# A change to a kernel

A Trainium2 kernel in raw Bass. Each change is traced through the code before it is run; then its result is given, and at the end why.

## The inputs

From the reference program:

~~~python
kernel_name = 'mk_flamingo_gated_d1_seqx_r4_d4fdd2'
~~~

The reference program's inputs, by name, type and shape:

~~~text
x: float32 [1, 2048, 256]
ctx_1024: float32 [1, 1601, 256]
g_xattn: float32 [1]
g_ffn: float32 [1]
L0_ffn_gate_w: float32 [256, 8]
L0_ffn_gate_b: float32 [8]
L0_ffn_expert_w: float32 [8, 256, 512]
L0_ffn_expert_b: float32 [8, 512]
L0_ffn_out_w: float32 [512, 256]
L0_ffn_out_b: float32 [256]
~~~

## The kernel

This version passes the check below. Parts that the changes do not touch are left out, as marked.

~~~python
from contextlib import ExitStack
import concourse.bass as bass
from concourse import mybir
ALU = mybir.AluOpType
ACT = mybir.ActivationFunctionType
F32 = mybir.dt.float32
F16 = mybir.dt.float16
I32 = mybir.dt.int32
AX_X = mybir.AxisListType.X
P = 128
BANK = 512
LN2 = 0.6931471805599453
PROB_SHIFT = 10 * LN2
CTX_SCALE = 2.0 ** 16
C_UNSCALE = 2.0 ** -16
W_SCALE = 2.0 ** 8
M_SCALE = 2.0 ** -8
OUT_UNSCALE = 2.0 ** -8
EPS = 1e-5
def bass_flamingo_gated_block(
    nc: bass.Bass,
    x: bass.AP,
# ... lines 23 to 33 left out
):
    _, T, D = x.shape
    S = ctx_rows.shape[1]
    NE, H, _ = expert_wt.shape
    O = out_w.shape[1]
    NT = T // P
    NS = -(-S // P)
    NF = S // P
    REST = S - NF * P
    SPARE = P - REST
    LEFT = REST - SPARE
    KD = D // P
    KH = H // P
    NC = T // BANK
    WS = 2
    NU = NE * KD
    WU = 4
    XG = 4
    NX = NT // XG
    POOL_T = T - BANK
    NSL = NT + NE - 1
    ROW = D + 3
    R_RS, R_NMR, R_ID = D, D + 1, D + 2
    ID_BITS = 3
    GROUP = 8
    WORDS = -(-NSL // GROUP)
    NOBODY = 1 << 20
    REGION = P + T
    EMPTY0 = NE * REGION
    assert 0 < LEFT and REST + LEFT <= P
    assert KD == 2 and NC == 4 and NS == NF + 1 and NF % 2 == 0 and D == O == 256 and NE == 1 << ID_BITS
    def below(i, n):
        return isinstance(i, int) and i < n
    with ExitStack() as stack:
        def sb(name, shape, dt):
            return stack.enter_context(nc.sbuf_tensor(name, shape, dt))
        def sem(name):
            return stack.enter_context(nc.semaphore(name))
# ... lines 72 to 77 left out
        wT = prob[:, :, :].rearrange("p b t -> p (b t)").bitcast(F16)[:, 0:WU * 2 * KH * P].rearrange(
            "p (u s c d) -> p u s c d", u=WU, s=2, c=KH)
        yT_hi = sb("yT_hi", [P, KD, T], F16)
        yT_lo = sb("yT_lo", [P, KD, T], F16)
        fold_hi, fold_lo = yT_hi, yT_lo
        cT_hi = sb("cT_hi", [P, NS, D], F16)
        cT_lo = sb("cT_lo", [P, NS, D], F16)
        ctxn_hi, ctxn_lo = cT_hi, cT_lo
        p_hi = sb("p_hi", [P, NS, T], F16)
        p_lo = sb("p_lo", [P, NS, T], F16)
        ow = p_lo[:, NF, :].bitcast(F32).rearrange("p (c o) -> p c o", c=KH)
        wT_late = [p[:, NF - KH:NF, :] for p in (p_hi, p_lo)]
        srt = p_lo[:, :, :].rearrange("p j t -> p (j t)")[:, 0:NSL * ROW * 2].bitcast(F32).rearrange("p (s w) -> p s w", w=ROW)
        srt_id = p_lo[:, :, :].rearrange("p j t -> p (j t)")[:, 0:NSL * ROW * 2].bitcast(I32).rearrange("p (s w) -> p s w", w=ROW)
        bias2 = p_hi[0:2, 0, 0:NE * O]
        assert NSL * ROW * 2 <= (NF - KH) * T and NU - WU <= NT and NU == NT
        stage = sb("stage", [P, KD * S], F32)
        ctxT = stage[:, :].rearrange("p (k s) -> p k s", k=KD)
        ew = stage[:, 0:WS * KH * D].rearrange("p (w c d) -> p w c d", w=WS, c=KH)
        late = ctx[:, :, :].rearrange("p j d -> p (j d)")
        y2 = late[:, 0:4 * D].rearrange("p (b d) -> p b d", b=4)
        y2T = late[:, 4 * D:8 * D].bitcast(F16).rearrange("p (b s k t) -> p b s k t", b=4, s=2, k=KD)
        bias_f = late[0:NE, 8 * D:9 * D]
        bias_hl = late[0:NE, 9 * D:10 * D].bitcast(F16).rearrange("e (s o) -> e s o", s=2)
        rest = 10 * D
        full = late[:, rest:rest + NE * NT].rearrange("p (e n) -> p e n", e=NE)
        before = late[:, rest + NE * NT:rest + NE * (NT + NE)].rearrange("p (e f) -> p e f", e=NE)
        rest += NE * (NT + NE)
        ended, begun, where = [late[:, rest + n * NSL * NE:rest + (n + 1) * NSL * NE].rearrange("p (s e) -> p s e", e=NE)
                               for n in range(3)]
        empty = sb("empty", [P, ROW], F32)
        empty_id = empty[:, :].bitcast(I32)[:, R_ID:R_ID + 1]
        ow_hi = sb("ow_hi", [P, KH, O], F16)
        ow_lo = sb("ow_lo", [P, KH, O], F16)
        eb = sb("eb", [P, KH, NE], F32)
        eb_hi = sb("eb_hi", [P, KH, NE], F16)
        eb_lo = sb("eb_lo", [P, KH, NE], F16)
        ob = sb("ob", [NE, O], F32)
        gw = sb("gw", [P, KD, NE], F32)
        gw_hi = sb("gw_hi", [P, KD, NE], F16)
        gw_lo = sb("gw_lo", [P, KD, NE], F16)
        gb = sb("gb", [P, NE], F32)
        gates = sb("gates", [P, 2], F32)
        tgates = sb("tgates", [P, 2], F32)
        gscale = sb("gscale", [P, 3], F32)
        ctxn_rest = sb("ctxn_rest", [P, D], F16)
        ctxn = sb("ctxn", [P, D], F32)
        ident = sb("ident", [P, P], F32)
        ones16 = sb("ones16", [P, P], F16)
        lower16 = sb("lower16", [P, P], F16)
        desc = sb("desc", [P, NE], F32)
        count_i = sb("count_i", [P, NSL], I32)
        first_i = sb("first_i", [P, NE], I32)
        where_i = sb("where_i", [P, NSL, NE], I32)
        first = sb("first", [P, NE], F32)
        where0 = sb("where0", [P, NSL, NE], F32)
        id_unit = sb("id_unit", [P, WORDS, GROUP], F32)
        slots = sb("slots", [P, NSL], F32)
        thr = sb("thr", [P, NT], F32)
        earlier = sb("earlier", [P, NE, NE], F32)
        eps = sb("eps", [P, 1], F32)
        spare = sb("spare", [P, 2], F32)
        held = sb("held", [P, 1], F32)
        stat6 = sb("stat6", [P, NT, 6], F32)
        stat2 = sb("stat2", [P, NT, 2], F32)
        sd = sb("sd", [P, NT], F32)
        rs = sb("rs", [P, NT], F32)
        newt = sb("newt", [P, NT], F32)
        nmr = sb("nmr", [P, NT], F32)
        cmax = sb("cmax", [P, NC], F32)
        smax = sb("smax", [P, NS], F32)
        nbias = sb("nbias", [P, NS], F32)
        zsum = sb("zsum", [P, NS], F32)
        rz = sb("rz", [P, NS], F32)
        bstat6 = sb("bstat6", [P, 2, 6], F32)
        bstat2 = sb("bstat2", [P, 2, 2], F32)
        bsd = sb("bsd", [P, 2], F32)
        lg = sb("lg", [P, NE], F32)
        lmax = sb("lmax", [P, 1], F32)
        wsel = sb("wsel", [P, NE], F32)
        wmax = sb("wmax", [P, 1], F32)
        onehot = sb("onehot", [P, NT, NE], F16)
        seen = sb("seen", [P, NT + 1, NE], F16)
        placing = sb("placing", [P, NE], F32)
        place = sb("place", [P, NT], I32)
        tiles = sb("tiles", [P, NE], F32)
        start = sb("start", [P, NE], F32)
        end = sb("end", [P, NE], F32)
        slot_f = sb("slot_f", [P, NSL], F32)
        slot_id = sb("slot_id", [P, WORDS, GROUP], F32)
        slot_ids = sb("slot_ids", [P, WORDS], I32)
        end_row = sb("end_row", [P, NE], F32)
        slot_row = sb("slot_row", [P, NSL], I32)
        ps = stack.enter_context(nc.psum_tensor("ps", [P, 8, BANK], F32))
        C_BANKS, FOLD_BANKS, T_BANKS, G_BANK, R_BANK, BIAS_BANK = (7, 5), (2, 3, 4, 7), (6, 0), 1, 0, 4
        logits_ps = ps[:, G_BANK, 0:NE]
        rank_ps = ps[:, R_BANK, 0:NE]
        count_ps = ps[:, G_BANK, NE:2 * NE]
        sorted_rows = nc.dram_tensor("sorted_rows", [NE * REGION + P, ROW], F32, kind="Internal").ap()
        def sems(text):
            return [sem(name) for name in text.split()]
        x_first = sem("x_first")
        x_loaded = [sem(f"x_loaded{g}") for g in range(NX)]
        ctxT_loaded = [sem(f"ctxT_loaded{g}") for g in range(3)]
        ew_loaded = [sem(f"ew_loaded{w}") for w in range(WS)]
        slot_loaded = [sem(f"slot_loaded{s}") for s in range(NSL)]
        ctx_loaded, small_loaded, ow_loaded, bias_loaded, bias_spread = sems(
            "ctx_loaded small_loaded ow_loaded bias_loaded bias_spread")
        sorted_out, padded, out_stored = sems("sorted_out padded out_stored")
        ident_zeroed, eps_ready, ident_ready, consts_ready, empty_ready, iota_done = sems(
            "ident_zeroed eps_ready ident_ready consts_ready empty_ready iota_done")
        stat6_done, stat2_done, sd_ready, rs_done, nmr_done, y_act, y_pool = sems(
            "stat6_done stat2_done sd_ready rs_done nmr_done y_act y_pool")
        tr_ready, tr_hi_done, tr_lo_done, cT_hi_done, cT_ready = sems(
            "tr_ready tr_hi_done tr_lo_done cT_hi_done cT_ready")
        tanh_done, gscale_ready, w_scaled, w_hi_done, w_ready = sems("tanh_done gscale_ready w_scaled w_hi_done w_ready")
        chunk_ready, cmax_done = sems("chunk_ready cmax_done")
        scores_ready, smax_done, nbias_ready, exp_done, p_hi_ready, p_lo_ready, p_lo_pool_ready = sems(
            "scores_ready smax_done nbias_ready exp_done p_hi_ready p_lo_ready p_lo_pool_ready")
        rz_ready, ctxn_done, ctxn_hi_done, ctxn_ready = sems("rz_ready ctxn_done ctxn_hi_done ctxn_ready")
        bias_acc, bias_step, rest_ready = sems("bias_acc bias_step rest_ready")
        wT_scaled, wT_hi_done, wT_lo_done, fold_ready, fold_hi_done, fold_lo_done = sems(
            "wT_scaled wT_hi_done wT_lo_done fold_ready fold_hi_done fold_lo_done")
        c_ready, x1_done, b6_done, b2_done, bsd_ready, brs_done, bnmr_ready = sems(
            "c_ready x1_done b6_done b2_done bsd_ready brs_done bnmr_ready")
        y2_ready, y2T_ready, y2T_hi_done, y2T_lo_done = sems("y2_ready y2T_ready y2T_hi_done y2T_lo_done")
        logits_ready, lg_done, lmax_done, wsel_done, wmax_done, onehot_ready, seen_ready = sems(
            "logits_ready lg_done lmax_done wsel_done wmax_done onehot_ready seen_ready")
        rank_ready, place_added, place_masked, place_ready = sems("rank_ready place_added place_masked place_ready")
        counts_ready, route_step, slot_ids_ready, slot_row_ready = sems(
            "counts_ready route_step slot_ids_ready slot_row_ready")
        z_act, z_dve, zT_ready, zT_hi_done, zT_lo_done, o_ready, o_done = sems(
            "z_act z_dve zT_ready zT_hi_done zT_lo_done o_ready o_done")
        x_view = x.rearrange("a (p i) d -> p (a i) d", i=NT)
        out_rows = out.rearrange("a t d -> (a t) d")
        ctx_full = ctx_rows[:, 0:NF * P, :].rearrange("a (j p) d -> p (a j) d", p=P)
        ctx_rest = ctx_rows[0, NF * P:S, :]
        ctxT_view = ctx_cols.rearrange("(k p) s -> p k s", p=P)
        CT_CUTS = (0, 2 * P, 8 * P, S)
        def group_io(n):
            src = ps[:, 6 + n % 2, :].rearrange("p (k c) -> p k c", k=KD)
            return src, [t[:, :, 2 * n * P:2 * (n + 1) * P] for t in (yT_hi, yT_lo)]
        NG = NT // 2
        def weights(n, part):
            return wT[:, n, part, :, :] if below(n, WU) else wT_late[part][:, :, bass.ds((n - WU) * P, P)]
        block = stack.enter_context(nc.Block())
        @block.sync
        def _(sp):
            sp.dma_start(xt[:, 0:2, :], x_view[:, 0:2, :]).then_inc(x_first, 16)
            sp.dma_start(xt[:, 2:XG, :], x_view[:, 2:XG, :]).then_inc(x_loaded[0], 16)
            for g in range(1, NX):
                sp.dma_start(xt[:, XG * g:XG * (g + 1), :], x_view[:, XG * g:XG * (g + 1), :]).then_inc(x_loaded[g], 16)
            for g in range(1, 3):
                a, b = CT_CUTS[g:g + 2]
                sp.dma_start(ctxT[:, :, a:b], ctxT_view[:, :, a:b]).then_inc(ctxT_loaded[g], 16)
            sp.dma_start(gates[:, 0:1], g_xattn.rearrange("(a b) -> a b", a=1).broadcast_to([P, 1])).then_inc(small_loaded, 16)
            sp.dma_start(gates[:, 1:2], g_ffn.rearrange("(a b) -> a b", a=1).broadcast_to([P, 1])).then_inc(small_loaded, 16)
            sp.dma_start(gw[:, :, :], gate_w.rearrange("(k p) e -> p k e", p=P)).then_inc(small_loaded, 16)
            sp.dma_start(gb[:, :], gate_b.rearrange("(a e) -> a e", a=1).broadcast_to([P, NE])).then_inc(small_loaded, 16)
            sp.dma_start(eb[:, :, :], expert_bt.rearrange("(c p) e -> p c e", p=P)).then_inc(small_loaded, 16)
            sp.dma_start(ow, out_w.rearrange("(c p) o -> p c o", p=P)).then_inc(ow_loaded, 16)
            sp.dma_start(ctx[:, 0:NF, :], ctx_full).then_inc(ctx_loaded, 16)
            sp.dma_start(ctx[0:REST, NF, :], ctx_rest).then_inc(ctx_loaded, 16)
            sp.dma_start(ob[:, :], out_b.rearrange("(a o) -> a o", a=1).broadcast_to([NE, O])).then_inc(bias_loaded, 16)
            sp.wait_ge(cT_ready, NS)
            def load_expert(e):
                sp.dma_start(ew[:, e % WS, :, :], expert_wt[e].rearrange("(c p) d -> p c d", p=P)).then_inc(ew_loaded[e % WS], 16)
            for e in range(WS):
                load_expert(e)
            sp.wait_ge(p_hi_ready, NS)
            sp.wait_ge(w_ready, KH)
            sp.dma_start(p_hi[REST:P, NF, :], p_hi[0:SPARE, NF, :]).then_inc(rest_ready, 16)
            sp.dma_start(p_lo[REST:REST + LEFT, NF, :], p_hi[SPARE:REST, NF, :]).then_inc(rest_ready, 16)
            sp.wait_ge(ctxn_ready, NS)
            sp.dma_start(ctxn_hi[REST:P, NF, :], ctxn_lo[0:SPARE, NF, :]).then_inc(rest_ready, 16)
            sp.dma_start(ctxn_rest[0:REST, :], ctxn_hi[0:REST, NF, :]).then_inc(rest_ready, 16)
            sp.dma_start(ctxn_rest[REST:REST + LEFT, :], ctxn_lo[SPARE:REST, NF, :]).then_inc(rest_ready, 16)
            for e in range(WS, NE):
                sp.wait_ge(wT_lo_done, KD * (e - WS + 1))
                load_expert(e)
            sp.wait_ge(empty_ready, 2)
            for e in range(NE + 1):
                sp.dma_start(sorted_rows[e * REGION:e * REGION + P, :], empty[:, :]).then_inc(padded, 16)
            sp.wait_ge(bias_step, 4)
            sp.wait_ge(c_ready, NT)
            for h in range(2):
                sp.dma_start(bias2[h:h + 1, :].rearrange("a (e o) -> a e o", e=NE),
                             bias_hl[:, h, :]).then_inc(bias_spread, 16)
            sp.wait_ge(slot_row_ready, 1)
            sp.wait_ge(sorted_out, 16 * NT)
            sp.wait_ge(padded, 16 * (NE + 1))
            for s in range(NSL):
                row = nc.sync.value_load(slot_row[0:1, s:s + 1], min_val=0, max_val=EMPTY0)
                sp.dma_start(srt[:, s, :], sorted_rows[bass.ds(row, P), :]).then_inc(slot_loaded[s], 16)
            sp.wait_ge(out_stored, 16 * NSL)
        @block.gpsimd
        def _(pool):
# ... lines 275 to 279 left out
            def split_columns(j, r):
                hi, lo = [t[:, j, :].rearrange("p (k c) -> p k c", k=KD)[:, :, 0:r] for t in (cT_hi, cT_lo)]
                src = ctxT[:, :, j * P:j * P + r]
                nc.gpsimd.tensor_copy(hi, src).then_inc(cT_hi_done, 1)
                pool.wait_ge(cT_hi_done, j + 1)
                nc.gpsimd.tensor_tensor(lo, src, hi, ALU.subtract).then_inc(cT_ready, 1)
            def norm_tiles(g):
                pool.wait_ge(nmr_done, g + 1)
                for i in range(XG * g + 2, XG * (g + 1)):
                    nc.gpsimd.tensor_scalar(ynorm[:, i, :], xt[:, i, :], rs[:, i:i + 1], nmr[:, i:i + 1],
                                            ALU.mult, ALU.add).then_inc(y_pool, 1)
# ... lines 291 to 303 left out
            def normalise_context(j, b, r):
                hi = ctxn_hi[0:r, bass.ds(j, 1), :].rearrange("p a d -> p (a d)")
                lo = ctxn_lo[0:r, bass.ds(j, 1), :].rearrange("p a d -> p (a d)")
                pool.wait_ge(ctxn_done, j + 1)
                nc.gpsimd.tensor_copy(hi, ctxn[0:r, :]).then_inc(ctxn_hi_done, 1)
                pool.wait_ge(ctxn_hi_done, j + 1)
                nc.gpsimd.tensor_tensor(lo, ctxn[0:r, :], hi, ALU.subtract).then_inc(ctxn_ready, 1)
                pool.wait_ge(p_hi_ready, j + 1)
                nc.gpsimd.tensor_tensor(p_lo[0:r, bass.ds(j, 1), POOL_T:T].rearrange("p a t -> p (a t)"), prob[0:r, b, POOL_T:T],
                                        p_hi[0:r, bass.ds(j, 1), POOL_T:T].rearrange("p a t -> p (a t)"),
                                        ALU.subtract).then_inc(p_lo_pool_ready, 1)
# ... lines 315 to 340 left out
            def split_weight(n, whole, hi, lo):
                nc.gpsimd.tensor_scalar(whole, whole, W_SCALE, None, ALU.mult).then_inc(w_scaled, 1)
                pool.wait_ge(w_scaled, n + 1)
                nc.gpsimd.tensor_copy(hi, whole).then_inc(w_hi_done, 1)
                pool.wait_ge(w_hi_done, n + 1)
                nc.gpsimd.tensor_tensor(lo, whole, hi, ALU.subtract).then_inc(w_ready, 1)
            def split_out_w(c):
                split_weight(c, ow[:, c, :], ow_hi[:, c, :], ow_lo[:, c, :])
# ... lines 349 to 373 left out
            def weight_low(n):
                unit = ew[:, n // KD % WS, :, n % KD * P:(n % KD + 1) * P]
                pool.wait_ge(wT_hi_done, n + 1)
                nc.gpsimd.tensor_scalar(unit, unit, W_SCALE, None, ALU.mult).then_inc(wT_scaled, 1)
                pool.wait_ge(wT_scaled, n + 1)
                nc.gpsimd.tensor_tensor(weights(n, 1), unit, weights(n, 0), ALU.subtract).then_inc(wT_lo_done, 1)
            def scatter(i):
                pool.wait_ge(place_ready, i + 1)
                pool.wait_ge(bnmr_ready, i + 1)
                nc.gpsimd.indirect_dma_start(sorted_rows, bass.IndirectOffsetOnAxis(ap=place[:, i:i + 1], axis=0),
                                             xr[:, i, :], None).then_inc(sorted_out, 16)
            for n in range(NU):
                weight_low(n)
                if n >= 3:
# ... lines 388 to 390 left out
            for s in range(NSL):
                pool.wait_ge(o_done, s + 1)
                nc.gpsimd.indirect_dma_start(out_rows, bass.IndirectOffsetOnAxis(ap=srt_id[:, s, R_ID:R_ID + 1], axis=0),
                                             srt[:, s, 0:D], None, bounds_check=T - 1, oob_is_err=False).then_inc(out_stored, 16)
        @block.scalar
        def _(act):
# ... lines 397 to 399 left out
            def root(g):
                act.wait_ge(stat2_done, XG * (g + 1))
                nc.scalar.activation(sd[:, XG * g:XG * (g + 1)], stat2[:, XG * g:XG * (g + 1), 1], ACT.Sqrt,
                                     bias=eps[:, 0:1]).then_inc(sd_ready, 1)
            def norm_tiles(g):
                act.wait_ge(nmr_done, g + 1)
                for i in range(XG * g, XG * g + 2):
                    nc.scalar.activation(ynorm[:, i, :], xt[:, i, :], ACT.Identity, bias=nmr[:, i:i + 1],
                                         scale=rs[:, i:i + 1]).then_inc(y_act, 1)
            def group_high(n):
                src, (hi, _) = group_io(n)
                act.wait_ge(tr_ready, n + 1)
                nc.scalar.activation(hi, src, ACT.Copy).then_inc(tr_hi_done, 1)
# ... lines 413 to 424 left out
            def softmax(j, b, r):
                act.wait_ge(nbias_ready, j + 1)
                if not below(j, 2):
                    act.wait_ge(p_lo_ready, j - 1)
                    act.wait_ge(p_lo_pool_ready, j - 1)
                nc.scalar.activation(prob[0:r, b, :], ps[0:r, 4 * b:4 * b + 4, :].rearrange("p a c -> p (a c)"), ACT.Exp,
                                     bias=nbias[0:r, bass.ds(j, 1)], accum_out=zsum[0:r, bass.ds(j, 1)]).then_inc(exp_done, 1)
                act.wait_ge(exp_done, j + 1)
                nc.scalar.activation(p_hi[0:r, bass.ds(j, 1), :].rearrange("p a t -> p (a t)"), prob[0:r, b, :],
                                     ACT.Copy).then_inc(p_hi_ready, 1)
# ... lines 435 to 442 left out
            def weight_high(n, slot, k, uses):
                act.wait_ge(ew_loaded[slot], 16 * uses)
                if not below(n, WU):
                    act.wait_ge(c_ready, n - WU + 1)
                nc.scalar.activation(weights(n, 0), ew[:, slot, :, k * P:(k + 1) * P], ACT.Copy,
                                     scale=W_SCALE).then_inc(wT_hi_done, 1)
            def fold_hi_copy(n):
                e, k = n // KD, n % KD
                act.wait_ge(fold_ready, n + 1)
                nc.scalar.activation(fold_hi[:, k, e * O:(e + 1) * O], ps[:, FOLD_BANKS[n % 4], 0:O], ACT.Copy,
                                     scale=gscale[:, 1:2]).then_inc(fold_hi_done, 1)
            def y2T_out(i, b):
                act.wait_ge(y2T_ready, i + 1)
                if not below(i, 2):
                    act.wait_ge(logits_ready, i - 1)
                nc.scalar.activation(y2T[:, b, 0, :, :], ps[:, T_BANKS[0], 0:D].rearrange("p (k t) -> p k t", k=KD),
                                     ACT.Copy).then_inc(y2T_hi_done, 1)
            def norm2(i, b):
                act.wait_ge(b2_done, i + 1)
                nc.scalar.activation(bsd[:, b:b + 1], bstat2[:, b, 1:2], ACT.Sqrt, bias=eps[:, 0:1]).then_inc(bsd_ready, 1)
                act.wait_ge(bnmr_ready, i + 1)
                if not below(i, 2):
                    act.wait_ge(y2T_ready, i - 1)
                row = xr[:, bass.ds(i, 1), :].rearrange("p a d -> p (a d)")
                nc.scalar.activation(y2[:, b, :], row[:, 0:D], ACT.Identity, bias=row[:, R_NMR:R_NMR + 1],
                                     scale=row[:, R_RS:R_RS + 1]).then_inc(y2_ready, 1)
            def slot_norm(s):
                act.wait_ge(slot_loaded[s], 16)
                if s >= 4:
                    act.wait_ge(zT_ready, s - 3)
                nc.scalar.activation(y2[:, s % 4, :], srt[:, s, 0:D], ACT.Identity, bias=srt[:, s, R_NMR:R_NMR + 1],
                                     scale=srt[:, s, R_RS:R_RS + 1]).then_inc(z_act, 1)
            def slot_hi(s):
                act.wait_ge(zT_ready, s + 1)
                if s >= 4:
                    act.wait_ge(o_ready, s - 3)
                nc.scalar.activation(y2T[:, s % 4, 0, :, :], ps[:, T_BANKS[s % 2], 0:D].rearrange("p (k t) -> p k t", k=KD),
                                     ACT.Copy).then_inc(zT_hi_done, 1)
            act.wait_ge(ctxn_done, NS)
            act.wait_ge(p_lo_ready, NS)
            act.wait_ge(p_lo_pool_ready, NS)
            def step(s, u):
                y2T_out(s - 1, 1 - u)
                norm2(s, u)
# ... lines 487 to 502 left out
            y2T_out(NT - 1, 1)
            for n in range(3, NU - 2):
                fold_hi_copy(n)
                if 11 <= n < 13:
                    slot_norm(2 * (n - 11))
            slot_hi(0)
            slot_hi(1)
            fold_hi_copy(NU - 2)
            fold_hi_copy(NU - 1)
            slot_norm(4)
            for s in range(2, NSL):
                slot_hi(s)
                if s % 2 == 0 and s + 4 < NSL:
                    slot_norm(s + 4)
        @block.vector
        def _(dve):
            def aggregate(g):
                dve.wait_ge(stat6_done, XG * (g + 1))
                for i in range(XG * g, XG * (g + 1)):
                    nc.vector.bn_aggr(stat2[:, i, :], stat6[:, i, :]).then_inc(stat2_done, 1)
# ... lines 523 to 525 left out
                def statistic(h):
                    if g + 1 < NX:
                        i = XG * (g + 1) + h
                        nc.vector.bn_stats(stat6[:, i, :], xt[:, i, :]).then_inc(stat6_done, 1)
# ... lines 530 to 551 left out
            def group_low(n):
                src, (hi, lo) = group_io(n)
                dve.wait_ge(tr_hi_done, n + 1)
                nc.vector.tensor_tensor(lo, src, hi, ALU.subtract).then_inc(tr_lo_done, 1)
# ... lines 556 to 566 left out
            def chunk_max(c):
                dve.wait_ge(chunk_ready, c + 1)
                nc.vector.tensor_reduce(cmax[:, c:c + 1], ps[:, c, :], AX_X, ALU.max).then_inc(cmax_done, 1)
            chunk_max(0)
            chunk_max(1)
# ... lines 572 to 582 left out
            def row_max(j, b, r):
                dve.wait_ge(scores_ready, j)
                c = bass.ds(j, 1)
                nc.vector.tensor_reduce(smax[0:r, c], ps[0:r, 4 * b:4 * b + 4, :].rearrange("p a c -> p (a c)"), AX_X,
                                        ALU.max).then_inc(smax_done, 1)
                dve.wait_ge(smax_done, j + 1)
                nc.vector.tensor_scalar(nbias[0:r, c], smax[0:r, c], -1.0, PROB_SHIFT, ALU.mult, ALU.add).then_inc(nbias_ready, 1)
            def split_prob(j, b, r):
                c = bass.ds(j, 1)
                dve.wait_ge(exp_done, j + 1)
                nc.vector.reciprocal(rz[0:r, c], zsum[0:r, c]).then_inc(rz_ready, 1)
                dve.wait_ge(rz_ready, j + 1)
                if not below(j, 1):
                    dve.wait_ge(ctxn_ready, j)
                nc.vector.tensor_scalar(ctxn[0:r, :], ctx[0:r, c, :].rearrange("p a d -> p (a d)"), rz[0:r, c],
                                        gscale[0:r, 0:1], ALU.mult, ALU.mult).then_inc(ctxn_done, 1)
                dve.wait_ge(p_hi_ready, j + 1)
                nc.vector.tensor_tensor(p_lo[0:r, c, 0:POOL_T].rearrange("p a t -> p (a t)"), prob[0:r, b, 0:POOL_T],
                                        p_hi[0:r, c, 0:POOL_T].rearrange("p a t -> p (a t)"), ALU.subtract).then_inc(p_lo_ready, 1)
# ... lines 602 to 614 left out
            def fold_lo_part(n):
                e, k = n // KD, n % KD
                dve.wait_ge(fold_hi_done, n + 1)
                w = slice(e * O, (e + 1) * O)
                nc.vector.scalar_tensor_tensor(out=fold_lo[:, k, w], in0=ps[:, FOLD_BANKS[n % 4], 0:O], scalar=gscale[:, 1:2],
                                               in1=fold_hi[:, k, w], op0=ALU.mult, op1=ALU.subtract).then_inc(fold_lo_done, 1)
            def folded_bias():
                dve.wait_ge(ctxn_done, NS)
                dve.wait_ge(bias_acc, 1)
                dve.wait_ge(bias_loaded, 16)
                nc.vector.scalar_tensor_tensor(out=bias_f, in0=ps[0:NE, BIAS_BANK, 0:O], scalar=C_UNSCALE, in1=ob[:, :],
                                               op0=ALU.mult, op1=ALU.add).then_inc(bias_step, 1)
                dve.wait_ge(bias_step, 1)
                nc.vector.tensor_scalar(bias_f, bias_f, gscale[0:NE, 2:3], None, ALU.mult).then_inc(bias_step, 1)
                dve.wait_ge(bias_step, 2)
                nc.vector.tensor_copy(bias_hl[:, 0, :], bias_f).then_inc(bias_step, 1)
                dve.wait_ge(bias_step, 3)
                nc.vector.tensor_tensor(bias_hl[:, 1, :], bias_f, bias_hl[:, 0, :], ALU.subtract).then_inc(bias_step, 1)
            def choose(i):
                last = not below(i, 1)
                dve.wait_ge(logits_ready, i + 1)
                nc.vector.tensor_tensor(lg[:, :], logits_ps, gb[:, :], ALU.add).then_inc(lg_done, 1)
                if last:
                    place_add(i - 1)
                dve.wait_ge(lg_done, i + 1)
                nc.vector.tensor_reduce(lmax[:, :], lg[:, :], AX_X, ALU.max).then_inc(lmax_done, 1)
                if last:
                    place_mask(i - 1)
                dve.wait_ge(lmax_done, i + 1)
                nc.vector.scalar_tensor_tensor(out=wsel[:, :], in0=lg[:, :], scalar=lmax[:, 0:1], in1=desc[:, :],
                                               op0=ALU.is_equal, op1=ALU.mult).then_inc(wsel_done, 1)
                if last:
                    place_sum(i - 1)
                dve.wait_ge(wsel_done, i + 1)
                nc.vector.tensor_reduce(wmax[:, :], wsel[:, :], AX_X, ALU.max).then_inc(wmax_done, 1)
                dve.wait_ge(wmax_done, i + 1)
                nc.vector.tensor_scalar(onehot[:, bass.ds(i, 1), :].rearrange("p a e -> p (a e)"), wsel[:, :], wmax[:, 0:1],
                                        None, ALU.is_equal).then_inc(onehot_ready, 1)
                dve.wait_ge(onehot_ready, i + 1)
                nc.vector.tensor_tensor(seen[:, bass.ds(i + 1, 1), :], seen[:, bass.ds(i, 1), :], onehot[:, bass.ds(i, 1), :],
                                        ALU.add).then_inc(seen_ready, 1)
            def place_add(i):
                dve.wait_ge(rank_ready, i + 1)
                nc.vector.tensor_tensor(placing[:, :], rank_ps, first[:, :], ALU.add).then_inc(place_added, 1)
            def place_mask(i):
                dve.wait_ge(place_added, i + 1)
                nc.vector.tensor_tensor(placing[:, :], placing[:, :], onehot[:, bass.ds(i, 1), :].rearrange("p a e -> p (a e)"),
                                        ALU.mult).then_inc(place_masked, 1)
            def place_sum(i):
                dve.wait_ge(place_masked, i + 1)
                with nc.allow_low_precision(reason="small whole numbers"):
                    nc.vector.tensor_reduce(place[:, bass.ds(i, 1)], placing[:, :], AX_X, ALU.add).then_inc(place_ready, 1)
            def residual(i, b):
                row = xr[:, bass.ds(i, 1), :].rearrange("p a d -> p (a d)")
                dve.wait_ge(c_ready, i + 1)
                nc.vector.scalar_tensor_tensor(out=row[:, 0:D], in0=ps[:, C_BANKS[b], 0:D], scalar=C_UNSCALE, in1=row[:, 0:D],
                                               op0=ALU.mult, op1=ALU.add).then_inc(x1_done, 1)
                dve.wait_ge(x1_done, i + 1)
                nc.vector.memset(held[:, :], 0.0)
                nc.vector.bn_stats(bstat6[:, b, :], row[:, 0:D]).then_inc(b6_done, 1)
                dve.wait_ge(b6_done, i + 1)
                nc.vector.memset(held[:, :], 0.0)
                nc.vector.bn_aggr(bstat2[:, b, :], bstat6[:, b, :]).then_inc(b2_done, 1)
            def residual_scale(i, b):
                row = xr[:, bass.ds(i, 1), :].rearrange("p a d -> p (a d)")
                dve.wait_ge(bsd_ready, i + 1)
                nc.vector.reciprocal(row[:, R_RS:R_RS + 1], bsd[:, b:b + 1]).then_inc(brs_done, 1)
                dve.wait_ge(brs_done, i + 1)
                nc.vector.scalar_tensor_tensor(out=row[:, R_NMR:R_NMR + 1], in0=bstat2[:, b, 0:1], scalar=-1.0,
                                               in1=row[:, R_RS:R_RS + 1], op0=ALU.mult, op1=ALU.mult).then_inc(bnmr_ready, 1)
            def y2T_low(i, b):
                dve.wait_ge(y2T_hi_done, i + 1)
                nc.vector.tensor_tensor(y2T[:, b, 1, :, :], ps[:, T_BANKS[0], 0:D].rearrange("p (k t) -> p k t", k=KD),
                                        y2T[:, b, 0, :, :], ALU.subtract).then_inc(y2T_lo_done, 1)
            def route():
                step = [0]
                def done(ins):
                    step[0] += 1
                    ins.then_inc(route_step, 1)
                def wait():
                    dve.wait_ge(route_step, step[0])
                dve.wait_ge(counts_ready, 1)
                done(nc.vector.tensor_tensor(full, count_ps.unsqueeze(2).broadcast_to([P, NE, NT]),
                                             thr[:, :].unsqueeze(1).broadcast_to([P, NE, NT]), ALU.is_gt))
                place_add(NT - 1)
                wait()
                done(nc.vector.tensor_reduce(tiles[:, :], full, AX_X, ALU.add))
                place_mask(NT - 1)
                wait()
                done(nc.vector.tensor_tensor(before, tiles[:, :].unsqueeze(1).broadcast_to([P, NE, NE]), earlier[:, :, :], ALU.mult))
                place_sum(NT - 1)
                wait()
                done(nc.vector.tensor_reduce(start[:, :], before, AX_X, ALU.add))
                wait()
                done(nc.vector.tensor_tensor(end[:, :], start[:, :], tiles[:, :], ALU.add))
                done(nc.vector.scalar_tensor_tensor(out=end_row[:, :], in0=start[:, :], scalar=float(P), in1=count_ps,
                                                    op0=ALU.mult, op1=ALU.add))
                fold_lo_part(5)
                wait()
                per_slot = slots[:, :].unsqueeze(2).broadcast_to([P, NSL, NE])
                done(nc.vector.tensor_tensor(ended, end[:, :].unsqueeze(1).broadcast_to([P, NSL, NE]), per_slot, ALU.is_le))
                done(nc.vector.tensor_tensor(begun, start[:, :].unsqueeze(1).broadcast_to([P, NSL, NE]), per_slot, ALU.is_le))
                done(nc.vector.tensor_tensor(where, end_row[:, :].unsqueeze(1).broadcast_to([P, NSL, NE]), where0[:, :, :], ALU.add))
                wait()
                done(nc.vector.tensor_tensor(begun, begun, ended, ALU.subtract))
                fold_lo_part(6)
                wait()
                done(nc.vector.tensor_tensor(where, where, begun, ALU.mult))
                wait()
                done(nc.vector.tensor_reduce(slot_f[:, :], where, AX_X, ALU.add))
                fold_lo_part(7)
                wait()
                nc.vector.tensor_scalar(slot_row[:, :], slot_f[:, :], float(EMPTY0), None, ALU.add).then_inc(slot_row_ready, 1)
                fold_lo_part(8)
                dve.wait_ge(slot_row_ready, 1)
                done(nc.vector.tensor_reduce(slot_f[:, :], ended, AX_X, ALU.add))
                wait()
                flat = slot_id[:, :, :].rearrange("p g n -> p (g n)")[:, 0:NSL]
                units = id_unit[:, :, :].rearrange("p g n -> p (g n)")[:, 0:NSL]
                done(nc.vector.scalar_tensor_tensor(out=flat, in0=slot_f[:, :], scalar=float(NE - 1), in1=units,
                                                    op0=ALU.min, op1=ALU.mult))
                fold_lo_part(9)
                wait()
                with nc.allow_low_precision(reason="whole numbers of 24 bits"):
                    nc.vector.tensor_reduce(slot_ids[:, :], slot_id[:, :, :], AX_X, ALU.add).then_inc(slot_ids_ready, 1)
                fold_lo_part(10)
            def slot_norm(s):
                dve.wait_ge(slot_loaded[s], 16)
                if s >= 4:
                    dve.wait_ge(zT_ready, s - 3)
                nc.vector.tensor_scalar(y2[:, s % 4, :], srt[:, s, 0:D], srt[:, s, R_RS:R_RS + 1], srt[:, s, R_NMR:R_NMR + 1],
                                        ALU.mult, ALU.add).then_inc(z_dve, 1)
            def slot_lo(s):
                dve.wait_ge(zT_hi_done, s + 1)
                nc.vector.tensor_tensor(y2T[:, s % 4, 1, :, :], ps[:, T_BANKS[s % 2], 0:D].rearrange("p (k t) -> p k t", k=KD),
                                        y2T[:, s % 4, 0, :, :], ALU.subtract).then_inc(zT_lo_done, 1)
            def slot_sum(s):
                dve.wait_ge(o_ready, s + 1)
                if s % 2 == 0:
                    dve.wait_ge(z_act, s // 2 + 1)
                nc.vector.scalar_tensor_tensor(out=srt[:, s, 0:D], in0=ps[:, C_BANKS[s % 2], 0:O], scalar=OUT_UNSCALE,
                                               in1=srt[:, s, 0:D], op0=ALU.mult, op1=ALU.add).then_inc(o_done, 1)
            def step(s, u):
                choose(s - 2)
                y2T_low(s - 1, 1 - u)
                residual(s, u)
                residual_scale(s, u)
            folded_bias()
            residual(0, 0)
            residual_scale(0, 0)
            residual(1, 1)
            residual_scale(1, 1)
            y2T_low(0, 0)
            dve.wait_ge(consts_ready, 8 + NE + GROUP + 1)
            dve.wait_ge(w_ready, KH + 3)
            residual(2, 0)
            residual_scale(2, 0)
            y2T_low(1, 1)
            choose(0)
            step(3, 1)
            with dve.Fori(2, NT // 2) as h:
                step(2 * h, 0)
                step(2 * h + 1, 1)
            choose(NT - 2)
            for n in range(3):
                fold_lo_part(n)
            y2T_low(NT - 1, 1)
            choose(NT - 1)
            fold_lo_part(3)
            fold_lo_part(4)
            route()
            for n in range(11, NU - 2):
                fold_lo_part(n)
                if n < 13:
                    slot_norm(2 * (n - 11) + 1)
            slot_lo(0)
            slot_lo(1)
            fold_lo_part(NU - 2)
            fold_lo_part(NU - 1)
            slot_norm(5)
            slot_lo(2)
            slot_lo(3)
            slot_norm(7)
            for s in range(4, NSL):
                slot_sum(s - 4)
                slot_lo(s)
                if s % 2 == 1 and s + 4 < NSL:
                    slot_norm(s + 4)
            for s in range(NSL - 4, NSL):
                slot_sum(s)
        @block.tensor
        def _(pe):
            def transposes(n):
                bank = ps[:, 6 + n % 2, :]
                if n >= 2:
                    pe.wait_ge(tr_hi_done, n - 1)
                    pe.wait_ge(tr_lo_done, n - 1)
                g = n // 2
                if n % 2 == 0:
                    pe.wait_ge(y_act, 2 * g + 2)
                else:
                    pe.wait_ge(y_pool, 2 * g + 2)
                for k in range(KD):
                    for h in range(2):
                        ins = nc.tensor.transpose(bank[:, (2 * k + h) * P:(2 * k + h + 1) * P],
                                                  ynorm[:, 2 * n + h, k * P:(k + 1) * P], ident[:, :])
                ins.then_inc(tr_ready, 1)
            def score_products(j, b, r, chunks):
                for k in range(KD):
                    for part, others in ((cT_hi, (yT_hi, yT_lo)), (cT_lo, (yT_hi,))):
                        w = part[:, bass.ds(j, 1), :].rearrange("p a d -> p (a d)")[:, k * P:k * P + r]
                        for other in others:
                            for c in chunks:
                                first = k == 0 and part is cT_hi and other is yT_hi
                                last = k == KD - 1 and part is cT_lo
                                ins = nc.tensor.matmul(ps[0:r, 4 * b + c, :], w, other[:, k, c * BANK:(c + 1) * BANK],
                                                       start=first, stop=last)
                return ins
            def scores(j, b, r):
                pe.wait_ge(cT_ready, j + 1)
                pe.wait_ge(exp_done, j - 1)
                score_products(j, b, r, range(NC)).then_inc(scores_ready, 1)
            def first_scores(j, c):
                pe.wait_ge(tr_hi_done, NG if j == 1 and c >= 2 else 2 * c + 2)
                pe.wait_ge(tr_lo_done, NG if j == 1 and c >= 2 else 2 * c + 2)
                pe.wait_ge(cT_ready, j + 1)
                ins = score_products(j, j, P, [c])
                if j == 0:
                    ins.then_inc(chunk_ready, 1)
                elif c == NC - 1:
                    ins.then_inc(scores_ready, 1)
            def keep_warm(n):
                with pe.Fori(0, n // KH):
                    for c in range(KH):
                        nc.tensor.transpose(ps[:, 5, c * P:(c + 1) * P], ident[:, :], ident[:, :])
            pe.wait_ge(ident_ready, 1)
            pe.wait_ge(x_first, 16)
# ... lines 852 to 873 left out
            def fold_products(n):
                pe.wait_ge(wT_lo_done, n + 1)
                if n >= 4:
                    pe.wait_ge(fold_lo_done, n - 3)
                m = 0
                for c in range(KH):
                    for part, other in ((0, ow_hi), (0, ow_lo), (1, ow_hi)):
                        ins = nc.tensor.matmul(ps[:, FOLD_BANKS[n % 4], 0:O], weights(n, part)[:, c, :], other[:, c, :],
                                               start=m == 0, stop=m == 3 * KH - 1)
                        m += 1
                ins.then_inc(fold_ready, 1)
            def bias_products():
                m = 0
                for c in range(KH):
                    for part, other in ((eb_hi, ow_hi), (eb_hi, ow_lo), (eb_lo, ow_hi)):
                        ins = nc.tensor.matmul(ps[0:NE, BIAS_BANK, 0:O], part[:, c, :], other[:, c, :],
                                               start=m == 0, stop=m == 3 * KH - 1)
                        m += 1
                ins.then_inc(bias_acc, 1)
            def attend(i, b, tiles):
                if 0 in tiles and not below(i, 2):
                    pe.wait_ge(x1_done, i - 1)
                for j in tiles:
                    r = P if j < NF else REST
                    products = [(p_hi, ctxn_hi[0:r, j, :]), (p_hi, ctxn_lo[0:r, j, :]), (p_lo, ctxn_hi[0:r, j, :])]
                    if j == NF and not below(i, 2):
                        products = [(p_hi, ctxn_hi[:, j, :]), (p_lo, ctxn_rest[0:REST + LEFT, :])]
                    for m, (left, right) in enumerate(products):
                        ins = nc.tensor.matmul(ps[:, C_BANKS[b], 0:D], left[0:right.shape[0], j, bass.ds(i * P, P)], right,
                                               start=j == 0 and m == 0, stop=j == NS - 1 and m == len(products) - 1)
                if NS - 1 in tiles:
                    ins.then_inc(c_ready, 1)
            def y2_transposes(i, b):
                pe.wait_ge(y2_ready, i + 1)
                if not below(i, 1):
                    pe.wait_ge(y2T_lo_done, i)
                for k in range(KD):
                    ins = nc.tensor.transpose(ps[:, T_BANKS[0], k * P:(k + 1) * P], y2[:, b, k * P:(k + 1) * P], ident[:, :])
                ins.then_inc(y2T_ready, 1)
            def logits(i, b):
                pe.wait_ge(y2T_lo_done, i + 1)
                if not below(i, 1):
                    pe.wait_ge(lg_done, i)
                m = 0
                for k in range(KD):
                    for part, other in ((0, gw_hi), (0, gw_lo), (1, gw_hi)):
                        ins = nc.tensor.matmul(logits_ps, y2T[:, b, part, k, :], other[:, k, :], start=m == 0, stop=m == 3 * KD - 1)
                        m += 1
                ins.then_inc(logits_ready, 1)
            def ranks(i):
                pe.wait_ge(seen_ready, i + 1)
                if not below(i, 1):
                    pe.wait_ge(place_added, i)
                nc.tensor.matmul(rank_ps, lower16[:, :], onehot[:, bass.ds(i, 1), :].rearrange("p a e -> p (a e)"),
                                 start=True, stop=False)
                nc.tensor.matmul(rank_ps, ones16[:, :], seen[:, bass.ds(i, 1), :].rearrange("p a e -> p (a e)"),
                                 start=False, stop=True).then_inc(rank_ready, 1)
            def counts():
                pe.wait_ge(seen_ready, NT)
                nc.tensor.matmul(count_ps, ones16[:, :], seen[:, NT, :], start=True, stop=True).then_inc(counts_ready, 1)
            EARLY = NF - 1
            pe.wait_ge(exp_done, NF)
            pe.wait_ge(w_ready, KH + 3)
            bias_products()
            pe.wait_ge(p_lo_ready, EARLY)
            pe.wait_ge(p_lo_pool_ready, EARLY)
            pe.wait_ge(ctxn_ready, EARLY)
            attend(0, 0, range(EARLY))
            attend(1, 1, range(EARLY))
            pe.wait_ge(p_lo_ready, NS)
            pe.wait_ge(p_lo_pool_ready, NS)
            pe.wait_ge(ctxn_ready, NS)
            attend(0, 0, range(EARLY, NS))
            attend(1, 1, range(EARLY, NS))
            def step(s, u):
                attend(s, u, range(4))
                ranks(s - 3)
                logits(s - 2, u)
                attend(s, u, range(4, 10))
                y2_transposes(s - 1, 1 - u)
                attend(s, u, range(10, NS))
            attend(2, 0, range(7))
            y2_transposes(0, 0)
            pe.wait_ge(rest_ready, 80)
            attend(2, 0, range(7, NS))
            logits(0, 0)
            y2_transposes(1, 1)
            attend(3, 1, range(5))
            logits(1, 1)
            attend(3, 1, range(5, 8))
            ranks(0)
            attend(3, 1, range(8, 10))
            y2_transposes(2, 0)
            attend(3, 1, range(10, NS))
            with pe.Fori(1, NT // 4) as h:
                for m in range(4):
                    step(4 * h + m, m % 2)
            fold_products(0)
            ranks(NT - 3)
            logits(NT - 2, 0)
            fold_products(1)
            pe.wait_ge(bias_step, 1)
            fold_products(2)
            y2_transposes(NT - 1, 1)
            ranks(NT - 2)
            pe.wait_ge(x1_done, NT - 1)
            fold_products(3)
            logits(NT - 1, 1)
            fold_products(4)
            fold_products(5)
            ranks(NT - 1)
            counts()
            for n in range(6, NU - 2):
                fold_products(n)
            def slot_transposes(s):
                pe.wait_ge(z_dve if s % 2 else z_act, s // 2 + 1)
                if s >= 2:
                    pe.wait_ge(zT_lo_done, s - 1)
                for k in range(KD):
                    ins = nc.tensor.transpose(ps[:, T_BANKS[s % 2], k * P:(k + 1) * P], y2[:, s % 4, k * P:(k + 1) * P], ident[:, :])
                ins.then_inc(zT_ready, 1)
            def slot_products(s):
                off = ((ids[s // GROUP] >> (ID_BITS * (s % GROUP))) & (NE - 1)) * O
                if s >= 2:
                    pe.wait_ge(o_done, s - 1)
                dst = ps[:, C_BANKS[s % 2], 0:O]
                nc.tensor.matmul(dst, ones16[0:2, :], bias2[:, bass.ds(off, O)], start=True, stop=False)
                pe.wait_ge(zT_lo_done, s + 1)
                m = 0
                for k in range(KD):
                    for part, other in ((0, fold_hi), (0, fold_lo), (1, fold_hi)):
                        ins = nc.tensor.matmul(dst, y2T[:, s % 4, part, k, :], other[:, k, bass.ds(off, O)],
                                               start=False, stop=m == 3 * KD - 1)
                        m += 1
                ins.then_inc(o_ready, 1)
            pe.wait_ge(slot_ids_ready, 1)
            ids = [nc.tensor.value_load(slot_ids[0:1, g:g + 1], min_val=0, max_val=(1 << ID_BITS * GROUP) - 1)
                   for g in range(WORDS)]
            slot_transposes(0)
            slot_transposes(1)
            fold_products(NU - 2)
            fold_products(NU - 1)
            slot_transposes(2)
            slot_transposes(3)
            pe.wait_ge(fold_hi_done, NU)
            pe.wait_ge(fold_lo_done, NU)
            pe.wait_ge(bias_spread, 32)
            for s in range(4, NSL):
                slot_products(s - 4)
                slot_transposes(s)
            for s in range(NSL - 4, NSL):
                slot_products(s)
_INS = [('x', None), ('ctx_1024', None), ('ctx_1024', (2, 1, 0)), ('g_xattn', None), ('g_ffn', None), ('L0_ffn_gate_w', None),
        ('L0_ffn_gate_b', None), ('L0_ffn_expert_w', (0, 2, 1)), ('L0_ffn_expert_b', (1, 0)), ('L0_ffn_out_w', None),
        ('L0_ffn_out_b', None)]
_OUTS = [((1, 2048, 256), 'float32')]
def kernel(**inputs):
    import numpy as _np
    import concourse.bacc as _bacc
    from concourse import mybir as _mybir
    from concourse.bass_utils import run_bass_kernel_spmd as _run
    nc = _bacc.Bacc("TRN2", target_bir_lowering=False, num_devices=1)
    arrays, args = {}, []
    for name, order in _INS:
        a = _np.asarray(inputs[name])
        if order is not None:
            a = a.transpose(order)
            name = name + "_t"
        a = _np.ascontiguousarray(a)
        if name == "ctx_1024_t":
            a = a.reshape(a.shape[0:2])
        arrays[f"in_{name}_dram"] = a
        args.append(nc.dram_tensor(f"in_{name}_dram", a.shape, _mybir.dt.from_np(a.dtype), kind="ExternalInput").ap())
    for i, (shape, dtype) in enumerate(_OUTS):
        dt = _mybir.dt.from_np(_np.dtype(dtype))
        args.append(nc.dram_tensor(f"out_{i}_dram", shape, dt, kind="ExternalOutput").ap())
    bass_flamingo_gated_block(nc, *args)
    r = _run(nc, [arrays], core_ids=[0])
    got = tuple(r.results[0][f"out_{i}_dram"] for i in range(len(_OUTS)))
    return got[0]
~~~

## The check

Each version is built for the chip and then run in the instruction-level simulator with its race detector on. The run must end, and the outputs must be finite and agree with the reference within bounds. A version can fail by a data race, a semaphore race, a deadlock, NaN or inf, wrong values, a read of memory that it has not written, or a refusal by the build. The simulator fills memory that was never written with NaN and refuses most reads of bytes that still belong to an earlier tile. The race detector takes semaphore waits and drains, with what follows from them, as order. Queue order serves between TensorE's matmuls and transposes, except in the row-tile case below; on another engine it does not order a compute instruction's write after an earlier compute instruction's read, whatever the distance. It also counts as data races, when nothing orders them, two engines on one PSUM bank and 32-partition quadrant, reads included; two matmuls from different row tiles of one tiling mode into one bank and quadrant; and two Pool instructions in which different Q7 cores both read or both write the same 16 partitions, the cores being counted from each operand's start partition. A wait on an engine's compute instruction covers its earlier compute instructions. Most reads of SBUF or PSUM bytes last written under another tensor's name are refused, padding included.

## Change 1, to the kernel above

~~~diff
--- before.py
+++ after.py
@@ -170,6 +170,7 @@
         slot_row = sb("slot_row", [P, NSL], I32)
         ps = stack.enter_context(nc.psum_tensor("ps", [P, 8, BANK], F32))
         C_BANKS, FOLD_BANKS, T_BANKS, G_BANK, R_BANK, BIAS_BANK = (7, 5), (2, 3, 4, 7), (6, 0), 1, 0, 4
+        O_BANKS = C_BANKS[::-1]
         logits_ps = ps[:, G_BANK, 0:NE]
         rank_ps = ps[:, R_BANK, 0:NE]
         count_ps = ps[:, G_BANK, NE:2 * NE]
@@ -752,7 +753,7 @@
                 dve.wait_ge(o_ready, s + 1)
                 if s % 2 == 0:
                     dve.wait_ge(z_act, s // 2 + 1)
-                nc.vector.scalar_tensor_tensor(out=srt[:, s, 0:D], in0=ps[:, C_BANKS[s % 2], 0:O], scalar=OUT_UNSCALE,
+                nc.vector.scalar_tensor_tensor(out=srt[:, s, 0:D], in0=ps[:, O_BANKS[s % 2], 0:O], scalar=OUT_UNSCALE,
                                                in1=srt[:, s, 0:D], op0=ALU.mult, op1=ALU.add).then_inc(o_done, 1)
             def step(s, u):
                 choose(s - 2)
@@ -996,11 +997,13 @@
                 off = ((ids[s // GROUP] >> (ID_BITS * (s % GROUP))) & (NE - 1)) * O
                 if s >= 2:
                     pe.wait_ge(o_done, s - 1)
-                dst = ps[:, C_BANKS[s % 2], 0:O]
+                dst = ps[:, O_BANKS[s % 2], 0:O]
                 nc.tensor.matmul(dst, ones16[0:2, :], bias2[:, bass.ds(off, O)], start=True, stop=False)
                 pe.wait_ge(zT_lo_done, s + 1)
                 m = 0
                 for k in range(KD):
+                    if s == 0 and k == KD - 1:
+                        pe.wait_ge(fold_lo_done, NU)
                     for part, other in ((0, fold_hi), (0, fold_lo), (1, fold_hi)):
                         ins = nc.tensor.matmul(dst, y2T[:, s % 4, part, k, :], other[:, k, bass.ds(off, O)],
                                                start=False, stop=m == 3 * KD - 1)
@@ -1015,8 +1018,7 @@
             fold_products(NU - 1)
             slot_transposes(2)
             slot_transposes(3)
-            pe.wait_ge(fold_hi_done, NU)
-            pe.wait_ge(fold_lo_done, NU)
+            pe.wait_ge(fold_lo_done, NU - 1)
             pe.wait_ge(bias_spread, 32)
             for s in range(4, NSL):
                 slot_products(s - 4)
~~~

### Trace

1. The hunks, in order.
   - Hunk 1 adds `O_BANKS = C_BANKS[::-1]`, which is (5, 7) against C_BANKS (7, 5).
   - Hunk 2 makes `slot_sum` read PSUM bank `O_BANKS[s % 2]`.
   - Hunk 3 makes `slot_products` write that bank and adds `pe.wait_ge(fold_lo_done, NU)` at s == 0, k == KD - 1.
   - Hunk 4 drops the `fold_hi_done, NU` wait and lowers the `fold_lo_done` wait from NU to NU - 1.
   - Constants: NE = 8 and KD = 2, so NU = 16. NT = 16, so NSL = 23.

2. Do writer and reader agree on the bank? Slots 0, 2, 4, …, 22 are even and take bank 5 on both sides; slots 1, 3, …, 21 take bank 7. `slot_products(s)` for s >= 2 waits `o_done` >= s - 1. Slot 2 therefore waits for 1, which is `slot_sum(0)`, the reader of bank 5; slot 3 waits for 2, the reader of bank 7; slot 22 waits for 21, `slot_sum(20)` on bank 5. The distance of two still matches the alternation.

3. Who used bank 5 before slot 0? `attend(15, 1, …)` wrote it through C_BANKS[1], and `residual(15, 1)` read it on the Vector engine. The old slot 0 went to bank 7, so bank 5 is now taken one slot sooner. Is that read covered? PE ran `y2_transposes(NT - 1, 1)`, which waits `y2_ready` >= 16. That increment follows `act.wait_ge(bnmr_ready, 16)`, and bnmr 16 was issued after `dve.wait_ge(x1_done, 16)`. The `fold_lo_done` wait of 15 also covers it, because `residual(15)` is earlier on the same engine. Covered.

4. Who used bank 7 before slot 1? FOLD_BANKS[n % 4] is 7 for n = 3, 7, 11 and 15. `fold_products(15)` writes it; `fold_hi_copy(15)` on the Scalar engine and `fold_lo_part(15)` on the Vector engine read it. Under the weaker wait of 15, could slot 1 start while fold 15 is still being read? PE issues slot 0, with the added wait for 16, then `slot_transposes(4)`, then slot 1. `fold_lo_part(15)` is the sixteenth increment and itself waits `fold_hi_done` >= 16, so both reads precede slot 1's first matmul. Until that wait, slot 0 touches only bank 5, so there is no bank conflict with the readers of bank 7. The Trainium skill places collisions per bank and quadrant, and these are different banks.

5. What does slot 0 read with only 15 folds finished? Fold n fills `fold_hi[:, k, e*O:(e+1)*O]` with e = n // 2, k = n % 2. At k = 0 slot 0 reads plane 0 at `off` = expert * 256, at most 1792, ending at 2048. Plane 0 is filled by the even n, the last being n = 14, which is the fifteenth increment. So even expert 7 is complete in plane 0.
   Plane 1 at expert 7 belongs to n = 15. The added wait stands before the three k = 1 matmuls, so these reads follow it. Fold 15 writes only plane 1, disjoint from the k = 0 reads.

6. Is the removed `fold_hi_done` wait missed? `fold_lo_part(n)` holds on `fold_hi_done` >= n + 1 before it increments. The 15 therefore implies highs 0 to 14, and the 16 implies high 15. Semaphore order carries through.

7. Could the new wait block for ever? `fold_products(14)` and `(15)` precede it on PE. Fold 14 waits `fold_lo_done` >= 11 and fold 15 waits for 12, both from parts of earlier folds. On the Vector engine `slot_lo(0)`, `slot_lo(1)`, folds 14 and 15 come before any `slot_sum`; on the Scalar engine `slot_hi(0)`, `slot_hi(1)` precede `fold_hi_copy(14)` and `(15)`. Neither fold asks for an `o_ready`. No cycle.

8. Does a wait inside the accumulation group harm slot 0? The group starts with `start=True` on the bias product in bank 5, and no other matmul is issued into that bank before the last one. The bits the skill describes stay as this group set them. `fold_lo_done` is raised by one engine only, in its own order, so neither 15 nor 16 can be met by a different set of increments.

9. Operands are unchanged in kind: [P, 256] fp32 in one bank, read once from PSUM by `scalar_tensor_tensor`. `bias2` is still guarded by `bias_spread` >= 32. The riskiest new access is the k = 0 read and bank choice of slot 0 with fold 15 outstanding; the added `pe.wait_ge(fold_lo_done, NU)` closes plane 1 and bank 7. No fault was met, so the forecast is that the version passes.

Verdict before the run: it passes the check (chance of passing: 95 in 100).

### Result

The version passed the check.

## Why change 1 passed

A near version failed with a data race:

~~~text
PsumBankConflict: PSUM bank conflict (core 0): Activation READ(ps) and the earlier PE WRITE(ps) both use PSUM bank 7, partitions 0-31, and nothing orders them: the earlier instruction is PE instruction #1384 and engine Activation is only synchronized with PE instructions through #1379.
Prior Instruction I-3579 :  PE Matmult out=[dt.float32@ps_set+3584:[[4096, 128], [1, 256]]] in=[dt.float16@p_hi_set:R[PE_tmp_3577][[26624, 2], [1, 256]], dt.float16@ones16_set:[[128, 2], [1, 128]]] start_tensor_calc=True stop_tensor_calc=False tile_size=(32, 128) tile_position=(0, 0) 
[cut]
~~~

From that version to this one:

~~~diff
--- before.py
+++ after.py
@@ -171,4 +171,5 @@
         ps = stack.enter_context(nc.psum_tensor("ps", [P, 8, BANK], F32))
         C_BANKS, FOLD_BANKS, T_BANKS, G_BANK, R_BANK, BIAS_BANK = (7, 5), (2, 3, 4, 7), (6, 0), 1, 0, 4
+        O_BANKS = C_BANKS[::-1]
         logits_ps = ps[:, G_BANK, 0:NE]
         rank_ps = ps[:, R_BANK, 0:NE]
@@ -753,5 +754,5 @@
                 if s % 2 == 0:
                     dve.wait_ge(z_act, s // 2 + 1)
-                nc.vector.scalar_tensor_tensor(out=srt[:, s, 0:D], in0=ps[:, C_BANKS[s % 2], 0:O], scalar=OUT_UNSCALE,
+                nc.vector.scalar_tensor_tensor(out=srt[:, s, 0:D], in0=ps[:, O_BANKS[s % 2], 0:O], scalar=OUT_UNSCALE,
                                                in1=srt[:, s, 0:D], op0=ALU.mult, op1=ALU.add).then_inc(o_done, 1)
             def step(s, u):
@@ -997,5 +998,5 @@
                 if s >= 2:
                     pe.wait_ge(o_done, s - 1)
-                dst = ps[:, C_BANKS[s % 2], 0:O]
+                dst = ps[:, O_BANKS[s % 2], 0:O]
                 nc.tensor.matmul(dst, ones16[0:2, :], bias2[:, bass.ds(off, O)], start=True, stop=False)
                 pe.wait_ge(zT_lo_done, s + 1)
~~~

The weak point is slot 0's start with fold 15 still unread. `fold_products(15)` writes bank 7 (`FOLD_BANKS[3]`); `fold_hi_copy(15)` on Scalar and `fold_lo_part(15)` on Vector read it. PE now waits only for `fold_lo_done` >= 15 before slot 0, so both reads may be pending.

In the near version slot 0 took `C_BANKS[0]`, bank 7. Its `start=True` bias matmul wrote there with those reads unordered. The message names a PE write from `ones16` and `p_hi` (which holds `bias2`) into bank 7, followed by an Activation read; the reader is likely `fold_hi_copy(15)`. The original kernel was protected by its waits for `fold_hi_done` and `fold_lo_done` at NU before any `slot_products`.

`O_BANKS = C_BANKS[::-1]`, used in both `slot_products` and `slot_sum`, sends slot 0 to bank 5. Its last reader, `residual(15, 1)`, is already ordered through `y2_ready` >= 16. Bank 7 is first taken by slot 1, which follows slot 0's inner `pe.wait_ge(fold_lo_done, NU)`; that wait also covers fold 15's data for the k = 1 products. Plane 0 is complete at n = 14.

The deciding rule, that two engines may not use one PSUM bank and quadrant unordered, stands in the Trainium skill's PSUM page and in the message.

The trace in hindsight. The forecast was right. Step 4 decided it: bank 7 is taken by slot 1 only after the wait for 16, and slot 0 stays in bank 5. Step 3 cleared bank 5 and step 5 cleared the early k = 0 reads, `fold 15 writes only plane 1`. Recounted: NU = 16, NSL = 23, `off` at most 1792, folds 3, 7, 11 and 15 in bank 7, waits of 11 and 12 for folds 14 and 15. The calls of `norm2(15)` (step 3) and of `fold_hi_copy(0)` to `(2)` (step 6) stand in left-out lines; the second cover that step 3 gives, `fold_lo_done` of 15, is printed. The pass settles, in the simulator, the doubts over bank order, the dropped `fold_hi_done` wait and a cycle; the near run confirms that the bank swap is needed. A chip run is not run.

To carry over. When a wait for all units is lowered by one to start a consumer early, check not only the unfinished unit's output data but also which PSUM bank its pending readers still use, against the bank the consumer writes first.
